# A change to a kernel

A Trainium2 kernel in raw Bass. Each change is traced through the code before it is run; then its result is given, and at the end why.

## The inputs

From the reference program:

~~~python
kernel_name = 'mk_hybrid_d4_jaxref_r8_c36e2b'
~~~

The reference program's inputs, by name, type and shape:

~~~text
L0_attn_a_hidden_states: float32 [2, 1024, 128]
L0_attn_a_Wq: float32 [128, 128]
L0_attn_a_Wk: float32 [128, 128]
L0_attn_a_Wv: float32 [128, 128]
L0_attn_a_Wb: float32 [4, 128]
L0_attn_a_conv_q_w: float32 [128, 4]
L0_attn_a_conv_k_w: float32 [128, 4]
L0_attn_a_conv_v_w: float32 [128, 4]
L0_attn_a_fir_short_filt: float32 [4, 32, 5]
L0_attn_a_fir_long_filt: float32 [4, 32, 64]
L0_attn_a_gate_W1: float32 [128, 144]
L0_attn_a_gate_b1: float32 [128]
L0_attn_a_gate_W2: float32 [4, 128]
L0_attn_a_gate_b2: float32 [4]
L0_attn_a_gate_copy_bias: float32 [4]
L0_attn_a_gate_log_temp: float32 [4]
L0_attn_a_o_norm_w: float32 [32]
L0_attn_a_Wo: float32 [128, 128]
L0_attn_b_W_in: float32 [512, 128]
L0_attn_b_conv_w: float32 [256, 4]
L0_attn_b_conv_b: float32 [256]
L0_attn_b_W_x: float32 [40, 256]
L0_attn_b_W_dt: float32 [256, 8]
L0_attn_b_b_dt: float32 [256]
L0_attn_b_A_log: float32 [256, 16]
L0_attn_b_D: float32 [256]
L0_attn_b_W_out: float32 [128, 256]
L0_ffn_ln_g: float32 [128]
L0_ffn_ln_b: float32 [128]
L0_ffn_abel_w: float32 [128, 128]
L0_ffn_abel_b: float32 [128]
L0_ffn_gate_w_moe: float32 [128, 8]
L0_ffn_gate_b_moe: float32 [8]
L0_ffn_w1: float32 [8, 128, 512]
L0_ffn_b1: float32 [8, 512]
L0_ffn_w2: float32 [8, 512, 128]
L0_ffn_b2: float32 [8, 128]
L0_ffn_gens: float32 [3, 128, 128]
L0_ffn_mix_w: float32 [256, 1]
L0_ffn_mix_b: float32 [1]
L1_attn_a_Wq: float32 [128, 128]
L1_attn_a_Wk: float32 [128, 128]
L1_attn_a_Wv: float32 [128, 128]
L1_attn_a_Wo: float32 [128, 128]
L1_attn_b_w_qk: float32 [128, 128]
L1_attn_b_w_v: float32 [128, 128]
L1_attn_b_w_out: float32 [128, 128]
L1_attn_b_b_out: float32 [128]
L1_attn_b_rotations: float32 [16, 8, 4]
L1_ffn_w1_w: float32 [512, 128]
L1_ffn_w1_s: float32 [512]
L1_ffn_w2_w: float32 [512, 128]
L1_ffn_w2_s: float32 [512]
L1_ffn_h1_w: float32 [512, 512]
L1_ffn_h1_s: float32 [512]
L1_ffn_h2_w: float32 [512, 512]
L1_ffn_h2_s: float32 [512]
L1_ffn_w3_w: float32 [128, 512]
L1_ffn_w3_s: float32 [128]
L2_attn_a_mu0: float32 [128]
L2_attn_a_W_x0: float32 [160, 128]
L2_attn_a_W_x2: float32 [128, 160]
L2_attn_a_x_bias: float32 [5, 128]
L2_attn_a_W_r: float32 [64, 128]
L2_attn_a_W_w1: float32 [64, 128]
L2_attn_a_W_w2: float32 [64, 64]
L2_attn_a_b_w2: float32 [64]
L2_attn_a_W_k: float32 [64, 128]
L2_attn_a_W_v: float32 [128, 128]
L2_attn_a_W_g: float32 [128, 128]
L2_attn_a_bonus: float32 [4, 16]
L2_attn_a_gn_weight: float32 [128]
L2_attn_a_gn_bias: float32 [128]
L2_attn_a_W_o: float32 [128, 128]
L2_attn_b_WQ: float32 [128, 128]
L2_attn_b_WK: float32 [128, 128]
L2_attn_b_WV: float32 [128, 128]
L2_ffn_router_w: float32 [128, 16]
L2_ffn_wg_r: float32 [16, 128, 32]
L2_ffn_wu_r: float32 [16, 128, 32]
L2_ffn_wd_r: float32 [16, 32, 128]
L2_ffn_wg_s: float32 [2, 128, 64]
L2_ffn_wu_s: float32 [2, 128, 64]
L2_ffn_wd_s: float32 [2, 64, 128]
L3_attn_a_queries_weight: float32 [128, 128]
L3_attn_b_Wq: float32 [128, 128]
L3_attn_b_bq: float32 [128]
L3_attn_b_Wk: float32 [128, 128]
L3_attn_b_bk: float32 [128]
L3_attn_b_Wv: float32 [128, 128]
L3_attn_b_bv: float32 [128]
L3_attn_b_Wo: float32 [128, 128]
L3_attn_b_bo: float32 [128]
L3_ffn_Wg: float32 [128, 8]
L3_ffn_W1: float32 [8, 128, 512]
L3_ffn_b1: float32 [8, 512]
L3_ffn_W2: float32 [8, 512, 128]
L3_ffn_b2: float32 [8, 128]
~~~

## The kernel

This version passes the check below. Parts that the changes do not touch are left out, as marked.

~~~python
from contextlib import ExitStack, contextmanager
import numpy as np
import concourse.bass as bass
from concourse import mybir
F32 = mybir.dt.float32
BF16 = mybir.dt.bfloat16
U32 = mybir.dt.uint32
ALU = mybir.AluOpType
ACT = mybir.ActivationFunctionType
AX = mybir.AxisListType
P = 128
D = 128
BATCH = 2
SEQ = 1024
NTOK = BATCH * SEQ
BLK = 512
NBLK = NTOK // BLK
NTILE = NTOK // P
# ... lines 19 to 41 left out
def stage(nc, *names):
    with ExitStack() as st:
        sems = [st.enter_context(nc.semaphore(n, num=STAGE_SEMS + i)) for i, n in enumerate(names)]
        yield (Programs(nc), *sems)
        if sems:
            nc.all_engine_barrier(sems_to_clear=range(STAGE_SEMS, STAGE_SEMS + len(sems)))
        else:
            nc.all_engine_barrier()
def blk(i, n=BLK):
    return slice(i * n, (i + 1) * n)
class Core:
    def __init__(self, nc):
        self.nc, self.W, self.buffers = nc, {}, 0
    def sbuf(self, scope, name, shape, dt=F32):
        self.buffers += 1
        return scope.enter_context(self.nc.sbuf_tensor(f"{name}_{self.buffers}", shape, dt))
def turned_spread(nc, out, cols, ident):
    return nc.tensor.matmul(out, cols, ident, start=True, stop=True)
def layernorm(k, src, dst, gain=None, shift=None, beside=None):
    nc, PS = k.nc, k.PS
    sq, rstd = k.lnA, k.rstd
    TB = BLK // P
    with stage(nc, "mean_ready", "centered", "squared", "var_ready", "std_ready", "rstd_ready", "spread_ready", "scaled", "pool_own") as (block, mean_ready, centered, squared, var_ready, std_ready, rstd_ready, spread_ready, scaled, pool_own):
# ... lines 65 to 106 left out
        def _(dve):
# ... lines 108 to 110 left out
            def reciprocal(b):
                dve.wait_ge(std_ready, b + 1)
                nc.vector.reciprocal(rstd[:, TB * b:TB * b + TB], rstd[:, TB * b:TB * b + TB]).then_inc(rstd_ready, 1)
            def scale(b):
# ... lines 115 to 128 left out
CAP = 256
def route_top2(k, E, router, bias_row, mode, gT, slots=None):
    nc = k.nc
    with ExitStack() as st:
        def sb(n, shape, dt=F32):
            return k.sbuf(st, n, shape, dt)
        L = sb("rt_logits", [P, NTILE, E])
        EX = sb("rt_exp", [P, NTILE, E])
        V8 = sb("rt_v8", [P, NTILE, 8])
        I8 = sb("rt_i8", [P, NTILE, 8], U32)
        IF = sb("rt_if", [P, NTILE, 2])
        SC = sb("rt_sc", [P, 8, NTILE])
        OH = sb("rt_oh", [P, 4, NTILE, E])
# ... lines 142 to 144 left out
        with stage(nc, "logits_ready", "shifted", "exp_done", "oh_done", "turned", "copied", "own_d") as (block, logits_ready, shifted, exp_done, oh_done, turned, copied, own_d):
            @block.tensor
            def _(pe):
                for t in range(NTILE):
                    mm = nc.tensor.matmul(k.PS[:, 0, t * E:(t + 1) * E], k.XN[:, blk(t, P)], router, start=True, stop=True)
                mm.then_inc(logits_ready, 1)
                pe.wait_ge(oh_done, 1)
                for q in range(kinds):
                    for b in range(NBLK):
# ... lines 154 to 157 left out
                        mm.then_inc(turned, 1)
            @block.scalar
            def _(act):
                act.wait_ge(shifted, 1)
                if mode == "softmax2":
                    nc.scalar.activation(SC[:, 3, :], SC[:, 0, :], ACT.Sigmoid)
                    nc.scalar.activation(SC[:, 2, :], SC[:, 0, :], ACT.Sigmoid, scale=-1.0).then_inc(exp_done, 1)
                else:
                    nc.scalar.activation(SC[:, 1, :], SC[:, 0, :], ACT.Exp)
                    nc.scalar.activation(EX[:, :, :], EX[:, :, :], ACT.Exp).then_inc(exp_done, 1)
            @block.vector
            def _(dve):
                own = Link(dve, own_d)
                dve.wait_ge(logits_ready, 1)
# ... lines 172 to 185 left out
                nc.vector.tensor_tensor(SC[:, 0, :], V8[:, :, 1], V8[:, :, 0], ALU.subtract).then_inc(shifted, 1)
# ... lines 187 to 190 left out
                dve.wait_ge(exp_done, 1)
# ... lines 192 to 205 left out
                for q in range(kinds):
                    for b in range(NBLK):
                        dve.wait_ge(turned, q * NBLK + b + 1)
# ... lines 209 to 226 left out
def experts(k, w1, b1, w2, b2, gT, func, acc, H, gb, tmp, tb):
    nc, PS = k.nc, k.PS
    E, C = 8, 4
    with stage(nc, "gate_spread", "gate_copied", "hid_ready", "hid_done", "out_ready", "out_used", "own_d") as (block, gate_spread, gate_copied, hid_ready, hid_done, out_ready, out_used, own_d):
        @block.tensor
        def _(pe):
            def hidden(e):
                if e >= 2:
                    pe.wait_ge(gate_copied, e - 1)
                nc.tensor.matmul(PS[:, 6 + e % 2, :], k.sel8[:, e, :], gT[0:E, bass.ds(tb, BLK)], start=True, stop=True).then_inc(gate_spread, 1)
                for c in range(C):
                    if e:
                        pe.wait_ge(hid_done, C * (e - 1) + c + 1)
                    nc.tensor.matmul(PS[:, c, :], w1[:, e, blk(c, P)], k.XN[:, bass.ds(tb, BLK)], start=True, stop=True).then_inc(hid_ready, 1)
            def out(e):
                if e >= 2:
                    pe.wait_ge(out_used, e - 1)
                for c in range(C):
                    pe.wait_ge(hid_done, C * e + c + 1)
# ... lines 246 to 253 left out
        def _(act):
            for e in range(E):
# ... lines 256 to 258 left out
                nc.scalar.activation(gb[:, e % 2, :], PS[:, 6 + e % 2, :], ACT.Identity).then_inc(gate_copied, 1)
                if e >= 2:
                    act.wait_ge(out_ready, e - 1)
                for c in range(C):
                    act.wait_ge(hid_ready, C * e + c + 1)
                    nc.scalar.activation(H[:, e % 2, c, :], PS[:, c, :], func, bias=b1[:, e, c:c + 1]).then_inc(hid_done, 1)
# ... lines 265 to 271 left out
                nc.vector.scalar_tensor_tensor(out=dst, in0=PS[:, 4 + e % 2, :], scalar=b2[:, e:e + 1], in1=gb[:, e % 2, :], op0=ALU.add, op1=ALU.mult).then_inc(out_used, 1)
                dve.wait_ge(out_used, e + 1)
                if e:
                    own(nc.vector.tensor_tensor(acc, acc, tmp, ALU.add))
def expert_buffers(k, st):
    def sb(n, shape):
        return k.sbuf(st, n, shape, F32)
    return sb("moe_H", [P, 2, 4, BLK]), sb("moe_gb", [P, 2, BLK]), sb("moe_tmp", [P, BLK]), sb("moe_acc", [P, BLK])
# ... lines 280 to 286 stand in the diff
            return k.sbuf(st, n, shape, dt)
# ... lines 288 to 354 stand in the diff
                        mm = nc.tensor.transpose(PS[:, 6 + e % 2, blk(j, P)], XS[:, e, j, :], k.ident[:, :])
                    mm.then_inc(x_turned, 1)
                def hidden(e):
                    pe.wait_ge(x_copied, e + 1)
                    for c in range(C):
                        if e:
                            pe.wait_ge(hid_done, C * (e - 1) + c + 1)
                        nc.tensor.matmul(PS[:, c, 0:CAP], W["L3_ffn_W1"][:, e, blk(c, P)], XG[:, e % 2, :], start=True, stop=True).then_inc(hid_ready, 1)
                def output(e):
                    pe.wait_ge(hid_done, C * e + C)
                    if e >= 2:
                        pe.wait_ge(y_taken, e - 1)
                    for j in range(ST):
                        for c in range(C):
                            mm = nc.tensor.matmul(PS[:, 4 + e % 2, blk(j, P)], H[:, e % 2, c, blk(j, P)], W["L3_ffn_W2"][:, e, c, :], start=(c == 0), stop=(c == C - 1))
                    mm.then_inc(y_ready, 1)
                for t in range(NTILE):
                    mm = nc.tensor.matmul(PS[:, 0, t * E:(t + 1) * E], k.XN[:, blk(t, P)], W["L3_ffn_Wg"], start=True, stop=True)
                mm.then_inc(logits_ready, 1)
                for b in range(NBLK):
                    for j in range(TB):
                        mm = nc.tensor.transpose(PS[:, 1 + b, blk(j, P)], k.XN[:, blk(TB * b + j, P)], k.ident[:, :])
                    mm.then_inc(turned, 1)
                for q in range(2):
                    pe.wait_ge(picked, q + 1)
                    rank = PS[:, 5 + q, 0:NTILE * E].rearrange("p (t e) -> p t e", e=E)
                    nc.tensor.matmul(rank, UPTO[:, :], OH[:, q, :, :], start=True, stop=False)
                    for t in range(NTILE - 1):
                        mm = nc.tensor.matmul(rank[:, t + 1:NTILE, :], ALL[:, :], OH[:, q, t:t + 1, :].to_broadcast([P, NTILE - 1 - t, E]), start=False, stop=(t == NTILE - 2))
                    mm.then_inc(ranked, 1)
                    if q == 0:
# ... lines 386 to 391 stand in the diff
                for e in range(1, E):
                    if e + 1 < E:
                        turn(e + 1)
                    hidden(e)
                    output(e - 1)
# ... lines 397 to 403 stand in the diff
                    mm.then_inc(mixed, 1)
            @block.scalar
            def _(act):
# ... lines 407 to 412 stand in the diff
                nc.scalar.activation(k.warm[:, 0:1], k.eps_col[:, 0:1], ACT.Gelu_apprx_tanh)
                for e in range(E):
                    if e >= 2:
                        act.wait_ge(y_ready, e - 1)
                    for c in range(C):
                        act.wait_ge(hid_ready, C * e + c + 1)
                        nc.scalar.activation(H[:, e % 2, c, :], PS[:, c, 0:CAP], ACT.Gelu_apprx_tanh, bias=W["L3_ffn_b1"][:, e, c:c + 1]).then_inc(hid_done, 1)
            @block.vector
# ... lines 421 to 432 stand in the diff
                    m = nc.vector.max(V8[:, t, :], L[:, t, :])
                own(m)
                for t in range(NTILE):
                    m = nc.vector.max_index(I8[:, t, :], V8[:, t, :], L[:, t, :])
                own(m)
                own(nc.vector.tensor_copy(IF[:, :, :], I8[:, :, 0:2].rearrange("p t q -> p q t")))
                io = k.iota_row[:, 0:E].unsqueeze(1).to_broadcast([P, NTILE, E])
                for q in range(2):
                    nc.vector.tensor_tensor(OH[:, q, :, :], io, IF[:, q, :].unsqueeze(2).to_broadcast([P, NTILE, E]), ALU.is_equal).then_inc(picked, 1)
                nc.vector.tensor_tensor(SC[:, 0, :], V8[:, :, 1], V8[:, :, 0], ALU.subtract).then_inc(shifted, 1)
# ... lines 443 to 474 stand in the diff
                        dve.wait_ge(hid_ready, C * (e - 1))
                    nc.vector.tensor_copy(XG[:, e % 2, :], PS[:, 6 + e % 2, 0:CAP]).then_inc(x_copied, 1)
                def take(e):
# ... lines 478 to 489 stand in the diff
                    own(nc.vector.tensor_tensor(k.X[:, blk(b)], k.X[:, blk(b)], PS[:, b, :], ALU.add))
def expm_product(k):
    nc, PS, g = k.nc, k.PS, k.W["L0_ffn_gens"]
    ORDER, SQ = 12, 4
    coef = [1.0]
    for i in range(1, ORDER + 1):
        coef.append(coef[-1] / (i * 2.0 ** SQ))
    with ExitStack() as st:
        def sb(n):
            return k.sbuf(st, n, [P, 2, 3, P], F32)
# ... lines 500 to 505 left out
        with stage(nc, "g2_ready", "g2_copied", "g4_ready", "g4_copied", "g3_ready", "summed", "horner", "square_ready", "square_copied", "last_ready", "last_copied", "turn_ready", "turn_copied", "own_d") as (block, g2_ready, g2_copied, g4_ready, g4_copied, g3_ready, summed, horner, square_ready, square_copied, last_ready, last_copied, turn_ready, turn_copied, own_d):
# ... lines 507 to 542 left out
            def _(act):
                for s in range(2):
                    act.wait_ge(g2_ready, s + 1)
                    nc.scalar.activation(G2[:, s, :, :], triple(s), ACT.Identity).then_inc(g2_copied, 1)
                for s in range(2):
                    act.wait_ge(g4_ready, s + 1)
                    nc.scalar.activation(G4[:, s, :, :], triple(2 + s), ACT.Identity).then_inc(g4_copied, 1)
                for i in range(SQ - 1):
                    act.wait_ge(square_ready, 2 * i + 2)
                    nc.scalar.activation(T[(i + 1) % 2][:, 1, :, :], triple(2 + 2 * i + 1), ACT.Identity).then_inc(square_copied, 1)
            @block.vector
            def _(dve):
# ... lines 555 to 581 left out
                for h in range(2):
                    nc.vector.tensor_copy(k.mixm[:, h, :], k.W["L0_ffn_mix_w"][:, h:h + 1].to_broadcast([P, P])).then_inc(own_d, 1)
# ... lines 584 to 587 left out
def l0_ffn(k):
    nc, PS, W = k.nc, k.PS, k.W
    with ExitStack() as st:
# ... lines 591 to 596 left out
        with nc.Fori(0, NTOK - BLK + 1, BLK) as tb:
            experts(k, W["L0_ffn_w1"], W["L0_ffn_b1"], W["L0_ffn_w2"], W["L0_ffn_b2"], k.gT, ACT.Gelu, acc[:, :], H, gb, tmp[:, :], tb)
            with stage(nc, "mixed_ready", "ab", "na", "sig", "own_d") as (block, mixed_ready, ab, na, sig, own_d):
                abel, nonab, g = AB[:, 0, :], AB[:, 1, :], AB[:, 2, :]
                @block.tensor
                def _(pe):
                    nc.tensor.matmul(PS[:, 0, :], W["L0_ffn_abel_w"], k.XN[:, bass.ds(tb, BLK)], start=True, stop=True).then_inc(mixed_ready, 1)
# ... lines 604 to 628 left out
def l1_ffn(k):
    nc, PS, W = k.nc, k.PS, k.W
    C = 4
    layernorm(k, k.X, k.XN)
    with ExitStack() as st:
        G = k.sbuf(st, "l1f_G", [P, C, BLK], F32)
# ... lines 635 to 680 left out
def l2_ffn(k):
    nc, PS, W = k.nc, k.PS, k.W
# ... lines 683 to 685 left out
    with ExitStack() as st:
        G = k.sbuf(st, "l2f_G", [P, C + 1, BLK], F32)
# ... lines 688 to 733 left out
PAIRS = {8: [(a, c) for a in range(3) for c in range(3)],
         16: [(0, 0), (0, 1), (1, 0), (1, 1), (0, 2), (2, 0)]}
def head_attention(k, pre, causal):
    nc, PS, W = k.nc, k.PS, k.W
    HALF = NT // 2
# ... lines 739 to 753 left out
    SLOTS = 3
# ... lines 755 to 757 left out
    with ExitStack() as st:
        def sb(n, shape, dt=F32):
            return k.sbuf(st, n, shape, dt)
# ... lines 761 to 787 left out
            def sb(n, shape, dt=F32):
                return k.sbuf(early, n, shape, dt)
# ... lines 790 to 917 left out
        def sb(n, shape, dt=F32):
            return k.sbuf(st, n, shape, dt)
        PT = sb("at_pt", [P, SLOTS, HG, BLK])
        OT, ON, OC = sb("at_ot", [P, 2, BLK]), sb("at_on", [P, BATCH, NT, P]), sb("at_oc", [P, 2, BLK])
        with stage(nc, "rows_ready", "s_ready", "s_maxed", "padded", "m_turned", "own_d", "m_split", "st_ready", "exp_done", "pv_done",
# ... lines 923 to 925 left out
            MISC = 7
# ... lines 927 to 1079 left out
            def _(dve):
# ... lines 1081 to 1097 left out
                def split(u, h):
# ... lines 1099 to 1101 left out
                    turned = PS[0:16, MISC, 0:P]
# ... lines 1103 to 1146 left out
def l2b(k):
    nc, PS, W = k.nc, k.PS, k.W
    with ExitStack() as st:
        def sb(n, shape, dt=F32):
            return k.sbuf(st, n, shape, dt)
# ... lines 1152 to 1155 left out
        Z, E = sb("l2b_z", [P, 2, SEQ]), sb("l2b_e", [P, 2, SEQ])
        PT = sb("l2b_pt", [P, NT, P])
# ... lines 1158 to 1163 left out
        layernorm(k, k.X, k.XN, beside=layer_constants)
# ... lines 1165 to 1275 left out
def l3a(k):
    nc, PS, W = k.nc, k.PS, k.W
    with ExitStack() as st:
        def sb(n, shape, dt=F32):
            return k.sbuf(st, n, shape, dt)
        KM = sb("l3a_km", [P, 2, 4, BLK])
        QC, XT, XM = sb("l3a_q", [P, 4, P]), sb("l3a_xt", [P, 4, P]), sb("l3a_xm", [P, 4, 4, P])
        PT = sb("l3a_pt", [P, 2, 4, 4, P])
        S = sb("l3a_s", [P, P])
# ... lines 1285 to 1299 left out
        layernorm(k, k.X, k.XN, beside=layer_constants)
# ... lines 1301 to 1400 left out
def l0b(k):
    nc, PS, W = k.nc, k.PS, k.W
    NS, R = 16, 8
    with ExitStack() as st:
        def sb(n, shape, dt=F32):
            return k.sbuf(st, n, shape, dt)
# ... lines 1407 to 1409 left out
        BC, BCP, LOW = sb("mb_bc", [3 * 32, SEQ]), sb("mb_bcp", [3 * 32, SEQ], BF16), sb("mb_low", [3 * 32, SEQ], BF16)
# ... lines 1411 to 1420 left out
        layernorm(k, k.X, k.XN, beside=layer_constants)
# ... lines 1422 to 1594 left out
def head_constants(k, pool, own, out, scale, size=32):
    own(pool.memset(out, scale))
    v = out.rearrange("p (h d) -> p h d", d=size)
    own(pool.affine_select(out=v, in_=v, compare_op=ALU.is_ge, fill=0.0, base=0, pattern=[[-size, P // size], [0, size]], channel_multiplier=1))
    own(pool.affine_select(out=v, in_=v, compare_op=ALU.is_ge, fill=0.0, base=size - 1, pattern=[[size, P // size], [0, size]], channel_multiplier=-1))
def l2a(k):
    nc, PS, W = k.nc, k.PS, k.W
    DK = 16
    pre = "L2_attn_a_"
    with ExitStack() as st:
        def sb(n, shape, dt=F32):
            return k.sbuf(st, n, shape, dt)
        XS = sb("rw_x", [P, 1 + SEQ])
        DX, XX, XP, XP5 = sb("rw_dx", [P, SEQ]), sb("rw_xx", [P, 5, SEQ]), sb("rw_xp", [P, SEQ]), sb("rw_xp5", [32, SEQ])
        RKD = sb("rw_rkd", [P, 3, SEQ])
        HM, LOW = sb("rw_hm", [P, 3, SEQ], BF16), sb("rw_low", [P, 3, SEQ], BF16)
        T64 = sb("rw_t64", [64, SEQ])
        V, G = sb("rw_v", [P, SEQ]), sb("rw_g", [P, SEQ])
        KV, SS, SR = sb("rw_kv", [P, 2, SEQ]), sb("rw_ss", [P, 1 + SEQ]), sb("rw_sr", [P, 2, SEQ])
# ... lines 1614 to 1627 left out
        layernorm(k, k.X, k.XN, beside=layer_constants)
# ... lines 1629 to 1800 left out
def l0a(k):
    nc, PS, W = k.nc, k.PS, k.W
    pre = "L0_attn_a_"
    CH, CHUNKS = 32, BLK // 32
    TURNS = NTOK // 64
    PADC, PADV = 3, 64
    PIECE, SLOTS = 4, 4
# ... lines 1808 to 1810 left out
    with ExitStack() as st:
        def sb(n, shape, dt=F32):
            return k.sbuf(st, n, shape, dt)
# ... lines 1814 to 1831 left out
        KK = part(12288, NTOK)
# ... lines 1833 to 1840 left out
        KB, Q = KBQ[:, 0, :], KBQ[:, 1, :]
        G, OD, S = Q, KB, KK
# ... lines 1843 to 1850 left out
        PT = ARENA[:, 20608:20608 + 4096].rearrange("p (a b c d) -> p a b c d", a=2, b=2, c=2)
# ... lines 1852 to 1874 left out
        layernorm(k, k.X, k.XN, beside=layer_constants)
        with stage(nc, "exp_done", "taps_spread", "p_ready", "in_done", "beta_done", "v_done", "tap_done", "silu_done", "squared", "sum_ready", "log_done", "root_done", "norm_done", "own_d") as (block, exp_done, taps_spread, p_ready, in_done, beta_done, v_done, tap_done, silu_done, squared, sum_ready, log_done, root_done, norm_done, own_d):
# ... lines 1877 to 1879 left out
            def _(pe):
                def project(u):
# ... lines 1882 to 1886 left out
                    def values():
# ... lines 1888 to 1891 left out
                        for j in (3, 2, 1, 0):
                            first = 0 if u % 2 else 3 - j
                            at = u * BLK - (3 - j)
# ... lines 1895 to 1925 left out
            def _(act):
                def heads(u):
                    for n in range(2):
                        act.wait_ge(p_ready, 4 * u + n + (1 if u < 2 else 3))
                        at = PADC + u % 2 * BLK
# ... lines 1931 to 1973 left out
            def _(dve):
                own = Link(dve, own_d)
                def conv(u):
                    w = W[pre + "conv"]
                    for j in range(4):
                        for n, dst in enumerate((Q[:, blk(u)], KK[:, blk(u)])):
                            at = u % 2 * BLK + j
# ... lines 1981 to 2039 left out
        with stage(nc, "made", "fixed", "copied", "turned", "window_done", "slot0_in", "slot1_in", "slot2_in", "slot3_in", "ks_ready", "s_done", "o_taken", "fir_ready", "fir_done", "stored0", "stored1", "back_in") as (block, made, fixed, copied, turned, window_done, slot0_in, slot1_in, slot2_in, slot3_in, ks_ready, s_done, o_taken, fir_ready, fir_done, stored0, stored1, back_in):
# ... lines 2041 to 2046 left out
            OUT, GROUP = 128, 4
# ... lines 2048 to 2075 left out
            def _(pe):
# ... lines 2077 to 2110 left out
                def windows(s):
                    if s >= 2:
                        pe.wait_ge(window_done, s - 1)
                    for j in range(4):
                        b = 4 * s + j
                        at = b % (TURNS // 2) * 64
                        mm = nc.tensor.transpose(PS[:, 6 + s % 2, blk(j, P)], VP[:, b // (TURNS // 2), at:at + P], k.ident[:, :])
                    mm.then_inc(turned, 1)
                def outputs(n):
# ... lines 2120 to 2125 left out
                    for b in range(2):
                        at = out_at(i) + b * GROUP * CH + n % GROUP * CH
# ... lines 2128 to 2271 left out
        with stage(nc, "sq_done", "s_ready", "msq_done", "st_done", "sta_done", "h_ready", "h_done", "l_ready", "lt_done", "t_ready", "shifted", "exp_done", "w_done", "b_ready", "wt_done", "x_ready", "x_taken", "o_done", "o2_done", "r_ready", "ln_done", "rr_done", "or_done", "y_ready", "y_done", "own_d") as (block, sq_done, s_ready, msq_done, st_done, sta_done, h_ready, h_done, l_ready, lt_done, t_ready, shifted, exp_done, w_done, b_ready, wt_done, x_ready, x_taken, o_done, o2_done, r_ready, ln_done, rr_done, or_done, y_ready, y_done, own_d):
            t64 = lambda x: x.rearrange("p (b t) -> p b t", t=64)
            TILES = BLK // P
# ... lines 2275 to 2280 left out
            def _(pe):
# ... lines 2282 to 2319 left out
                def back(u):
# ... lines 2321 to 2411 left out
            def _(dve):
# ... lines 2413 to 2445 left out
                def scale(u):
# ... lines 2447 to 2473 left out
def l1b(k):
    nc, PS, W = k.nc, k.PS, k.W
    pre = "L1_attn_b_"
    NHEAD, NHASH, NBIN, HALF = 8, 8, 16, NT // 2
# ... lines 2478 to 2480 left out
    with ExitStack() as st:
        def sb(n, shape, dt=F32):
            return k.sbuf(st, n, shape, dt)
# ... lines 2484 to 2495 left out
        RQ, base = sb("ls_rq", [P, 2, HALF, HG]), sb("ls_base", [P, 2])
# ... lines 2497 to 2509 left out
        with ExitStack() as early:
            def sb(n, shape, dt=F32):
                return k.sbuf(early, n, shape, dt)
            CUT3, REST = sb("ls_cut3", [P, 4, 3, BLK], BF16), sb("ls_rest", [P, 2, BLK])
            EQ, OH = sb("ls_eq", [P, 3, 64, 8]), sb("ls_oh", [P, 2, 64, 8])
            MX, CD = sb("ls_mx", [P, 2, 64]), sb("ls_cd", [P, 2, 64])
            SQ, KN, RW = sb("ls_sq", [P, BLK]), sb("ls_kn", [P, BLK]), sb("ls_rw", [P, BLK])
            SS, RT, RK = sb("ls_ss", [P, 32]), sb("ls_rt", [P, 32]), sb("ls_rk", [P, 32])
            HM, W8 = sb("ls_hm", [P, NHEAD]), sb("ls_w8", [P, 8])
            RB = k.lnA[:, 0:BLK].rearrange("p (h n k) -> p h n k", h=NHEAD, n=NHASH)
            QC = k.lnA[:, BLK:3 * BLK].rearrange("p (a n) -> p a n", a=2)
# ... lines 2521 to 2752 left out
        def sb(n, shape, dt=F32):
            return k.sbuf(st, n, shape, dt)
        QH, KH = sb("ls_qh", [P, 2, HG, SEQ], BF16), sb("ls_kh", [P, 2, HG, SEQ], BF16)
        own_slots = sb("ls_pt", [P, OWN_SLOTS, 2 * BLK])
        PT = [own_slots[:, n, :] for n in range(OWN_SLOTS)] + [k.XN[:, 0:SEQ], k.XN[:, SEQ:NTOK], k.lnA[:, 0:SEQ], k.lnA[:, SEQ:NTOK]]
        SLOTS = len(PT)
# ... lines 2759 to 2761 left out
        with stage(nc, "scanned", "base_ready", "based", "val_done", "bin_ready", "rows_ready", "rows_done", "away", "kh_done", "shifted", "qh_done", "s_ready", "pen_done", "s_free", "m_turned", "m_split",
# ... lines 2763 to 2765 left out
            MISC, VALUES = 7, 6
# ... lines 2767 to 3039 left out
            def _(dve):
# ... lines 3041 to 3059 left out
                def split(u, h):
# ... lines 3061 to 3063 left out
                    turned = PS[0:16, MISC, 0:P]
# ... lines 3065 to 3091 left out
                for u in range(UNITS):
# ... lines 3093 to 3109 left out
                    for y in range(ITEMS):
# ... lines 3111 to 3113 left out
                        nc.vector.scalar_tensor_tensor(out=PT[n % SLOTS], in0=PT[n % SLOTS], scalar=3e38, in1=wide(2 * (y % 2)), op0=ALU.min, op1=ALU.mult).then_inc(p_done, 1)
# ... lines 3115 to 3176 left out
def weight_views(k, place, group):
    at = 0
# ... lines 3179 to 3196 left out
def await_loads(k, sem, count):
    with stage(k.nc) as (block,):
# ... lines 3199 to 3201 left out
def constants(k, st):
    nc = k.nc
    def sb(n, shape, dt=F32):
        return k.sbuf(st, n, shape, dt)
    k.ident = sb("ident", [P, P])
# ... lines 3207 to 3210 left out
    k.iota_row = sb("iota_row", [P, 16])
# ... lines 3212 to 3218 left out
    def attention_constants(pool, own):
        own(pool.memset(k.zeros16[:, :], 0.0))
        own(pool.memset(k.identb[:, :], 0.0))
        own(pool.affine_select(out=k.identb[:, :], in_=k.identb[:, :], compare_op=ALU.not_equal, fill=1.0, base=0, pattern=[[-1, P]], channel_multiplier=1))
        own(pool.memset(k.head_row[:, :], 0.0))
        own(pool.affine_select(out=k.head_row[:, :], in_=k.head_row[:, :], compare_op=ALU.not_equal, fill=1.0, base=0, pattern=[[-32, 4]], channel_multiplier=1))
    k.more.append(attention_constants)
    k.identb = sb("identb", [P, P], BF16)
    with stage(nc, "own_p") as (block, own_p):
        @block.gpsimd
        def _(pool):
            own = Link(pool, own_p)
            own(pool.memset(k.ident[:, :], 0.0))
            own(pool.affine_select(out=k.ident[:, :], in_=k.ident[:, :], compare_op=ALU.not_equal, fill=1.0, base=0, pattern=[[-1, P]], channel_multiplier=1))
            own(pool.memset(k.mean_mat[:, :], 1.0 / D))
            own(pool.memset(k.eps_col[:, :], EPS))
            own(pool.iota(k.iota_row[:, :], [[1, 16]], base=0, channel_multiplier=0, allow_small_or_imprecise_dtypes=True))
            own(pool.memset(k.sel8[:, :, :], 0.0))
            own(pool.affine_select(out=k.sel8[:, :, :], in_=k.sel8[:, :, :], compare_op=ALU.not_equal, fill=1.0, base=0, pattern=[[-1, 8], [0, P]], channel_multiplier=1))
            own(pool.memset(k.sel16[:, :, :], 0.0))
            own(pool.affine_select(out=k.sel16[:, :, :].rearrange("e c (q r) -> e c q r", r=32), in_=k.sel16[:, :, :].rearrange("e c (q r) -> e c q r", r=32),
                                   compare_op=ALU.not_equal, fill=1.0, base=0, pattern=[[-4, 4], [-1, 4], [0, 32]], channel_multiplier=1))
            for f in k.more:
                f(pool, own)
SUBLAYERS = ["l0a", "l0_ffn", "l0b", "l0_ffn", "l1a", "l1_ffn", "l1b", "l1_ffn",
             "l2a", "l2_ffn", "l2b", "l2_ffn", "l3a", "l3_ffn", "l3b", "l3_ffn"]
# ... lines 3245 to 3251 stand in the diff
        k.X = k.sbuf(st, "X", [P, NTOK])
        k.XN = k.sbuf(st, "XN", [P, NTOK])
        k.lnA = k.sbuf(st, "lnA", [P, NTOK])
        k.ffn_place = k.sbuf(st, "ffn_place", [P, FFN_COLS])
# ... lines 3256 to 3265 stand in the diff
            @block.sync
            def _(sp):
                sp.dma_start(places["L0"][:, :], ins["small_L0"]).then_inc(gens_loaded, 16)
                for b in range(NBLK):
                    sp.dma_start(k.X[:, blk(b)], ins["x"][:, blk(b)]).then_inc(small_loaded, 16)
                for g in SMALL_W:
                    if g != "L0":
                        sp.dma_start(places[g][:, :], ins["small_" + g]).then_inc(small_loaded, 16)
# ... lines 3274 to 3281 left out
        for i in range(first, last):
# ... lines 3283 to 3285 left out
            with ExitStack() as layer:
                if name.endswith("ffn"):
                    k.gT = k.sbuf(layer, "gates", [16, NTOK])
# ... lines 3289 to 3291 left out
        with stage(nc, "stored") as (block, stored):
            @block.sync
            def _(sp):
                for b in range(NBLK):
                    sp.dma_start(out[:, blk(b)], k.X[:, blk(b)]).then_inc(stored, 16)
                sp.wait_ge(stored, 16 * NBLK)
def layout(inputs):
# ... lines 3299 to 3301 left out
    r = {"x": i["L0_attn_a_hidden_states"].reshape(NTOK, D).T}
# ... lines 3303 to 3310 left out
    r["L0_ffn_gens"] = np.stack([g.transpose(1, 0, 2), g.transpose(2, 0, 1)], axis=1)
    for a, w1, w2 in (("L0_ffn_", "w1", "w2"), ("L3_ffn_", "W1", "W2")):
        r[a + w1] = i[a + w1].transpose(1, 0, 2).reshape(P, -1)
        r[a + w2] = i[a + w2].reshape(8, 4, P, D).transpose(2, 0, 1, 3).reshape(P, -1)
        r[a + "b1"] = i[a + "b1"].reshape(8, 4, P).transpose(2, 0, 1)
        r[a + "b2"] = i[a + "b2"].T
    r["L3_ffn_b2"] = np.broadcast_to(i["L3_ffn_b2"], (P, 8, D))
# ... lines 3318 to 3378 left out
    def pack(group):
        o = np.zeros((P, pack_columns(group)), np.float32)
        at = 0
# ... lines 3382 to 3400 left out
~~~

## The check

Each version is built for the chip and then run in the instruction-level simulator with its race detector on. The run must end, and the outputs must be finite and agree with the reference within bounds. A version can fail by a data race, a semaphore race, a deadlock, NaN or inf, wrong values, a read of memory that it has not written, or a refusal by the build. The simulator fills memory that was never written with NaN and refuses most reads of bytes that still belong to an earlier tile.

## Change 1, to the kernel above

~~~diff
--- before.py
+++ after.py
@@ -280,7 +280,7 @@
 def l3_ffn(k):
     nc, PS, W = k.nc, k.PS, k.W
     E, C, ST = 8, 4, CAP // P
-    SLOTS, PAIRS = E * CAP, 2 * NTILE
+    TILES, PAIRS = E * ST, 2 * NTILE
     TB = BLK // P
     with ExitStack() as st:
         def sb(n, shape, dt=F32):
@@ -288,67 +288,84 @@
         L, EX = sb("mr_logits", [P, NTILE, E]), sb("mr_exp", [P, NTILE, E])
         V8, I8 = sb("mr_v8", [P, NTILE, 8]), sb("mr_i8", [P, NTILE, 8], U32)
         IF, OH = sb("mr_if", [P, 2, NTILE]), sb("mr_oh", [P, 2, NTILE, E], BF16)
-        RK, SC = sb("mr_rk", [P, NTILE, E]), sb("mr_sc", [P, 8, NTILE])
-        R, S, KEEP, GATE = sb("mr_r", [P, 2, NTILE]), sb("mr_s", [P, 2, NTILE]), sb("mr_keep", [P, 2, NTILE]), sb("mr_gate", [P, 2, NTILE])
+        RK, SC = sb("mr_rk", [P, 2, NTILE, E]), sb("mr_sc", [P, 6, NTILE])
+        R, HALF, LOW = sb("mr_r", [P, 2, NTILE]), sb("mr_half", [P, 2, NTILE]), sb("mr_low", [P, 2, NTILE])
+        TILE, GONE = sb("mr_tile", [P, 2, NTILE]), sb("mr_gone", [P, 2, NTILE])
+        KEEP, GATE = sb("mr_keep", [P, 2, NTILE]), sb("mr_gate", [P, 2, NTILE])
         SEEN = sb("mr_seen", [P, E])
-        TO, FROM = sb("mr_to", [P, PAIRS], U32), sb("mr_from", [P, PAIRS], U32)
         UPTO, ALL = sb("mr_upto", [P, P], BF16), sb("mr_all", [P, P], BF16)
-        SPARE, ROW = sb("mr_spare", [P, 2, NTILE]), sb("mr_row", [P, 1])
+        PLACES, NAMES, ROW = sb("mr_places", [P, P], BF16), sb("mr_names", [P, 2, NTILE]), sb("mr_row", [P, 1])
+        SPARE = sb("mr_spare", [P, TILES])
+        INPLACE = sb("mr_inplace", [P, 2, NTILE, P], BF16)
+        INTILE, PAYLOAD = sb("mr_intile", [P, 2, NTILE, TILES], BF16), sb("mr_payload", [P, 2, NTILE, 2, TILES], BF16)
+        WHOSE, OVER, EMPTY = sb("mr_whose", [P, TILES]), sb("mr_over", [P, TILES]), sb("mr_empty", [P, TILES])
+        FROM, TO = sb("mr_from", [P, TILES], U32), sb("mr_to", [P, TILES], U32)
         XT = sb("mx_t", [P, NTILE, D])
         XS, XG = sb("mx_s", [P, E, ST, D]), sb("mx_g", [P, 2, CAP])
         H, Y = sb("mx_h", [P, 2, C, CAP]), sb("mx_y", [P, E, ST, D])
         YG, DG = sb("mx_yg", [P, 2, NTILE, D]), sb("mx_dg", [P, 2, NTILE, P])
-        fresh = k.scattered_count == 0
-        slot_x, slot_y, scattered, back = k.slot_x, k.slot_y, k.scattered, k.back
-        out_base, back_base = k.scattered_count, k.back_count
-        k.scattered_count += 16 * PAIRS
-        k.back_count += 16 * 2 * TB
+        fresh = k.filled_count == 0
+        x_rows, y_rows, filled, fetched = k.x_rows, k.y_rows, k.filled, k.fetched
+        fill_base, fetch_base = k.filled_count, list(k.fetched_count)
+        k.filled_count += 16 * TILES
+        for e in range(E):
+            k.fetched_count[e] += 16 * ST
         def tables(pool, own):
             own(pool.memset(ALL[:, :], 1.0))
             own(pool.memset(UPTO[:, :], 1.0))
             own(pool.affine_select(out=UPTO[:, :], in_=UPTO[:, :], compare_op=ALU.is_ge, fill=0.0, base=0, pattern=[[1, P]], channel_multiplier=-1))
-            own(pool.iota(SPARE[:, :, :].rearrange("p a b -> p (a b)"), [[P, PAIRS]], base=SLOTS, channel_multiplier=1, allow_small_or_imprecise_dtypes=True))
+            own(pool.iota(PLACES[:, :], [[1, P]], base=1, channel_multiplier=0, allow_small_or_imprecise_dtypes=True))
+            own(pool.iota(NAMES[:, :, :].rearrange("p a b -> p (a b)"), [[1, PAIRS]], base=1, channel_multiplier=0, allow_small_or_imprecise_dtypes=True))
             own(pool.iota(ROW[:, :], [[1, 1]], base=0, channel_multiplier=1, allow_small_or_imprecise_dtypes=True))
+            own(pool.iota(SPARE[:, :], [[P, TILES]], base=2 * NTOK + P, channel_multiplier=1, allow_small_or_imprecise_dtypes=True))
             if fresh:
-                own(pool.memset(XS[:, :, :, :], 0.0))
+                own(pool.memset(YG[:, :, :, :], 0.0))
         layernorm(k, k.X, k.XN, beside=tables)
-        with stage(nc, "cleared", "logits_ready", "shifted", "exp_done", "picked", "ranked", "counted", "placed", "turned", "rows_copied",
-                   "slots_01", "slots_23", "slots_45", "slots_67", "x_turned", "x_copied", "hid_ready", "hid_done", "y_ready", "y_taken",
-                   "y_stored", "diag_made", "mixed", "own_d") as (
-                       block, cleared, logits_ready, shifted, exp_done, picked, ranked, counted, placed, turned, rows_copied,
-                       slots_01, slots_23, slots_45, slots_67, x_turned, x_copied, hid_ready, hid_done, y_ready, y_taken,
-                       y_stored, diag_made, mixed, own_d):
-            loaded = (slots_01, slots_23, slots_45, slots_67)
+        with stage(nc, "cleared", "logits_ready", "shifted", "exp_done", "picked", "ranked", "counted", "in_tile", "in_place", "named", "found", "placed", "turned", "rows_copied",
+                   "rows_stored", "x_turned", "x_copied", "hid_ready", "hid_done", "y_ready", "y_taken",
+                   "diag_made", "block_0", "block_1", "block_2", "block_3", "mixed", "own_d") as (
+                       block, cleared, logits_ready, shifted, exp_done, picked, ranked, counted, in_tile, in_place, named, found, placed, turned, rows_copied,
+                       rows_stored, x_turned, x_copied, hid_ready, hid_done, y_ready, y_taken,
+                       diag_made, block_0, block_1, block_2, block_3, mixed, own_d):
+            back = (block_0, block_1, block_2, block_3)
             @block.sync
             def _(sp):
+                for b in range(NBLK):
+                    sp.wait_ge(rows_copied, b + 1)
+                    sp.dma_start(x_rows[blk(b), :].rearrange("(t p) d -> p t d", p=P), XT[:, TB * b:TB * b + TB, :]).then_inc(rows_stored, 16)
                 if fresh:
-                    sp.dma_start(slot_x[0:SLOTS, :].rearrange("(j p) d -> p j d", p=P), XS[:, :, :, :].rearrange("p e j d -> p (e j) d")).then_inc(cleared, 16)
-                sp.wait_ge(scattered, out_base + 16 * PAIRS)
-                for e in range(E):
-                    sp.dma_start(XS[:, e, :, :], slot_x[blk(e, CAP), :].rearrange("(j p) d -> p j d", p=P)).then_inc(loaded[e // 2], 16)
-                for e in range(E):
-                    sp.wait_ge(y_taken, e + 1)
-                    sp.dma_start(slot_y[blk(e, CAP), :].rearrange("(j p) d -> p j d", p=P), Y[:, e, :, :]).then_inc(y_stored, 16)
+                    for q in range(2):
+                        sp.dma_start(y_rows[blk(q, NTOK), :].rearrange("(t p) d -> p t d", p=P), YG[:, q, :, :]).then_inc(cleared, 16)
+                sp.wait_ge(filled, fill_base + 16 * TILES)
+                for b in range(NBLK):
+                    for q in range(2):
+                        sp.dma_start(YG[:, q, TB * b:TB * b + TB, :], y_rows[q * NTOK + b * BLK:q * NTOK + (b + 1) * BLK, :].rearrange("(t p) d -> p t d", p=P)).then_inc(back[b], 16)
             @block.gpsimd
             def _(pool):
+                def fetch(e):
+                    for j in range(ST):
+                        at = ST * e + j
+                        pool.indirect_dma_start(out=XS[:, e, j, :], out_offset=None, in_=x_rows[:, :], in_offset=bass.IndirectOffsetOnAxis(ap=FROM[:, at:at + 1], axis=0)).then_inc(fetched[e], 16)
+                def fill(e):
+                    pool.wait_ge(y_taken, e + 1)
+                    for j in range(ST):
+                        at = ST * e + j
+                        pool.indirect_dma_start(out=y_rows[:, :], out_offset=bass.IndirectOffsetOnAxis(ap=TO[:, at:at + 1], axis=0), in_=Y[:, e, j, :], in_offset=None).then_inc(filled, 16)
+                pool.wait_ge(rows_stored, 16 * NBLK)
+                pool.wait_ge(placed, 1)
+                fetch(0)
+                fetch(1)
+                fetch(2)
                 if fresh:
-                    pool.wait_ge(cleared, 16)
-                pool.wait_ge(rows_copied, NBLK)
-                for q in range(2):
-                    pool.wait_ge(placed, q + 1)
-                    for t in range(NTILE):
-                        at = q * NTILE + t
-                        pool.indirect_dma_start(out=slot_x[:, :], out_offset=bass.IndirectOffsetOnAxis(ap=TO[:, at:at + 1], axis=0), in_=XT[:, t, :], in_offset=None).then_inc(scattered, 16)
-                pool.wait_ge(y_stored, 16 * E)
-                for b in range(NBLK):
-                    for t in range(TB * b, TB * b + TB):
-                        for q in range(2):
-                            at = q * NTILE + t
-                            pool.indirect_dma_start(out=YG[:, q, t, :], out_offset=None, in_=slot_y[:, :], in_offset=bass.IndirectOffsetOnAxis(ap=FROM[:, at:at + 1], axis=0)).then_inc(back[b], 16)
+                    pool.wait_ge(cleared, 32)
+                for e in range(E):
+                    if e + 3 < E:
+                        fetch(e + 3)
+                    fill(e)
             @block.tensor
             def _(pe):
                 def turn(e):
-                    pe.wait_ge(loaded[e // 2], 32)
+                    pe.wait_ge(fetched[e], fetch_base[e] + 16 * ST)
                     if e >= 2:
                         pe.wait_ge(x_copied, e - 1)
                     for j in range(ST):
@@ -386,6 +403,13 @@
                         for t in range(NTILE):
                             mm = nc.tensor.matmul(PS[:, 7, 0:E], ALL[:, :], OH[:, 0, t, :], start=(t == 0), stop=(t == NTILE - 1))
                         mm.then_inc(counted, 1)
+                whose = PS[:, 0, 0:2 * TILES].rearrange("p (a b) -> p a b", b=TILES)
+                for q in range(2):
+                    pe.wait_ge(named, 2 * q + 2)
+                    for t in range(NTILE):
+                        pe.wait_ge(in_place, NTILE * q + t + 1)
+                        mm = nc.tensor.matmul(whose, INPLACE[:, q, t, :], PAYLOAD[:, q, t, :, :], start=(q == 0 and t == 0), stop=(q == 1 and t == NTILE - 1))
+                mm.then_inc(found, 1)
                 turn(0)
                 turn(1)
                 hidden(0)
@@ -397,7 +421,7 @@
                 output(E - 1)
                 pe.wait_ge(diag_made, 1)
                 for b in range(NBLK):
-                    pe.wait_ge(back[b], back_base + 16 * 2 * TB)
+                    pe.wait_ge(back[b], 32)
                     for j in range(TB):
                         for q in range(2):
                             mm = nc.tensor.matmul(PS[:, b, blk(j, P)], YG[:, q, TB * b + j, :], DG[:, q, TB * b + j, :], start=(q == 0), stop=(q == 1))
@@ -407,6 +431,9 @@
                 for b in range(NBLK):
                     act.wait_ge(turned, b + 1)
                     nc.scalar.activation(XT[:, TB * b:TB * b + TB, :].rearrange("p a b -> p (a b)"), PS[:, 1 + b, :], ACT.Identity).then_inc(rows_copied, 1)
+                for q in range(2):
+                    act.wait_ge(in_tile, q + 1)
+                    nc.scalar.activation(PAYLOAD[:, q, :, 0, :], INTILE[:, q, :, :], ACT.Identity, scale=ROW[:, 0:1]).then_inc(named, 1)
                 act.wait_ge(shifted, 2)
                 nc.scalar.activation(SC[:, 1, :], SC[:, 0, :], ACT.Exp)
                 nc.scalar.activation(EX[:, :, :], EX[:, :, :], ACT.Exp).then_inc(exp_done, 1)
@@ -421,12 +448,18 @@
             def _(dve):
                 own = Link(dve, own_d)
                 def place(q):
-                    own(nc.vector.tensor_reduce(R[:, q, :], RK[:, :, :], AX.X, ALU.add))
-                    nc.vector.tensor_scalar(KEEP[:, q, :], R[:, q, :], float(CAP), None, ALU.is_le)
-                    own(nc.vector.scalar_tensor_tensor(out=S[:, q, :], in0=IF[:, q, :], scalar=float(CAP), in1=R[:, q, :], op0=ALU.mult, op1=ALU.add))
-                    own(nc.vector.scalar_tensor_tensor(out=SC[:, 6, :], in0=S[:, q, :], scalar=-1.0, in1=SPARE[:, q, :], op0=ALU.add, op1=ALU.subtract))
-                    own(nc.vector.tensor_tensor(SC[:, 6, :], SC[:, 6, :], KEEP[:, q, :], ALU.mult))
-                    nc.vector.tensor_tensor(TO[:, blk(q, NTILE)], SC[:, 6, :], SPARE[:, q, :], ALU.add).then_inc(placed, 1)
+                    own(nc.vector.tensor_reduce(R[:, q, :], RK[:, q, :, :], AX.X, ALU.add))
+                    own(nc.vector.tensor_scalar(HALF[:, q, :], R[:, q, :], float(P), None, ALU.is_gt))
+                    nc.vector.tensor_scalar(GONE[:, q, :], R[:, q, :], float(CAP), 64.0, ALU.is_gt, ALU.mult)
+                    own(nc.vector.scalar_tensor_tensor(out=TILE[:, q, :], in0=IF[:, q, :], scalar=float(ST), in1=HALF[:, q, :], op0=ALU.mult, op1=ALU.add))
+                    nc.vector.scalar_tensor_tensor(out=LOW[:, q, :], in0=HALF[:, q, :], scalar=-float(P), in1=R[:, q, :], op0=ALU.mult, op1=ALU.add)
+                    own(nc.vector.tensor_tensor(TILE[:, q, :], TILE[:, q, :], GONE[:, q, :], ALU.add))
+                    nc.vector.tensor_tensor(INTILE[:, q, :, :], k.iota_row[:, 0:TILES].unsqueeze(1).to_broadcast([P, NTILE, TILES]), TILE[:, q, :].unsqueeze(2).to_broadcast([P, NTILE, TILES]), ALU.is_equal).then_inc(in_tile, 1)
+                    for t in range(NTILE):
+                        nc.vector.tensor_scalar(INPLACE[:, q, t, :], PLACES[:, :], LOW[:, q, t:t + 1], None, ALU.is_equal).then_inc(in_place, 1)
+                        if t == 0:
+                            dve.wait_ge(in_tile, q + 1)
+                            nc.vector.tensor_tensor(PAYLOAD[:, q, :, 1, :], INTILE[:, q, :, :], NAMES[:, q, :].unsqueeze(2).to_broadcast([P, NTILE, TILES]), ALU.mult).then_inc(named, 1)
                 dve.wait_ge(logits_ready, 1)
                 own(nc.vector.tensor_copy(L[:, :, :], PS[:, 0, 0:NTILE * E].rearrange("p (t e) -> p t e", e=E)))
                 for t in range(NTILE):
@@ -443,32 +476,22 @@
                 nc.vector.tensor_tensor(EX[:, :, :], L[:, :, :], V8[:, :, 0:1].to_broadcast([P, NTILE, E]), ALU.subtract).then_inc(shifted, 1)
                 dve.wait_ge(picked, 2)
                 dve.wait_ge(ranked, 1)
-                own(nc.vector.tensor_tensor(RK[:, :, :], PS[:, 5, 0:NTILE * E].rearrange("p (t e) -> p t e", e=E), OH[:, 0, :, :], ALU.mult))
+                own(nc.vector.tensor_tensor(RK[:, 0, :, :], PS[:, 5, 0:NTILE * E].rearrange("p (t e) -> p t e", e=E), OH[:, 0, :, :], ALU.mult))
                 place(0)
                 dve.wait_ge(counted, 1)
                 own(nc.vector.tensor_scalar(SEEN[:, :], PS[:, 7, 0:E], float(CAP), None, ALU.min))
                 dve.wait_ge(ranked, 2)
-                own(nc.vector.tensor_tensor(RK[:, :, :], PS[:, 6, 0:NTILE * E].rearrange("p (t e) -> p t e", e=E), SEEN[:, :].unsqueeze(1).to_broadcast([P, NTILE, E]), ALU.add))
-                own(nc.vector.tensor_tensor(RK[:, :, :], RK[:, :, :], OH[:, 1, :, :], ALU.mult))
-                dve.wait_ge(placed, 1)
+                own(nc.vector.tensor_tensor(RK[:, 1, :, :], PS[:, 6, 0:NTILE * E].rearrange("p (t e) -> p t e", e=E), SEEN[:, :].unsqueeze(1).to_broadcast([P, NTILE, E]), ALU.add))
+                own(nc.vector.tensor_tensor(RK[:, 1, :, :], RK[:, 1, :, :], OH[:, 1, :, :], ALU.mult))
                 place(1)
-                for q in range(2):
-                    own(nc.vector.tensor_scalar(SC[:, 7, :], S[:, q, :], ROW[:, 0:1], -1.0, ALU.subtract, ALU.add))
-                    own(nc.vector.tensor_tensor(SC[:, 7, :], SC[:, 7, :], KEEP[:, q, :], ALU.mult))
-                    own(nc.vector.tensor_scalar(FROM[:, blk(q, NTILE)], SC[:, 7, :], ROW[:, 0:1], None, ALU.add))
-                dve.wait_ge(exp_done, 1)
-                own(nc.vector.tensor_reduce(SC[:, 4, :], EX[:, :, :], AX.X, ALU.add))
-                own(nc.vector.reciprocal(SC[:, 2, :], SC[:, 4, :]))
-                own(nc.vector.tensor_tensor(SC[:, 3, :], SC[:, 1, :], SC[:, 2, :], ALU.mult))
-                own(nc.vector.scalar_tensor_tensor(out=SC[:, 5, :], in0=SC[:, 2, :], scalar=1e-9, in1=SC[:, 3, :], op0=ALU.add, op1=ALU.add))
-                own(nc.vector.reciprocal(SC[:, 5, :], SC[:, 5, :]))
-                for q in range(2):
-                    own(nc.vector.tensor_tensor(SC[:, 2 + q, :], SC[:, 2 + q, :], SC[:, 5, :], ALU.mult))
-                    own(nc.vector.tensor_tensor(GATE[:, q, :], SC[:, 2 + q, :], KEEP[:, q, :], ALU.mult))
-                for t in range(NTILE):
-                    for q in range(2):
-                        m = nc.vector.tensor_scalar(DG[:, q, t, :], k.ident[:, :], GATE[:, q, t:t + 1], None, ALU.mult)
-                m.then_inc(diag_made, 1)
+                dve.wait_ge(found, 1)
+                own(nc.vector.tensor_copy(EMPTY[:, :], PS[:, 0, TILES:2 * TILES]))
+                own(nc.vector.scalar_tensor_tensor(out=WHOSE[:, :], in0=EMPTY[:, :], scalar=float(P), in1=PS[:, 0, 0:TILES], op0=ALU.mult, op1=ALU.add))
+                own(nc.vector.tensor_scalar(OVER[:, :], WHOSE[:, :], float(NTOK + P), -float(NTOK), ALU.is_ge, ALU.mult))
+                own(nc.vector.scalar_tensor_tensor(out=OVER[:, :], in0=WHOSE[:, :], scalar=-float(P), in1=OVER[:, :], op0=ALU.add, op1=ALU.add))
+                nc.vector.tensor_scalar(FROM[:, :], OVER[:, :], 0.0, None, ALU.max)
+                own(nc.vector.scalar_tensor_tensor(out=EMPTY[:, :], in0=EMPTY[:, :], scalar=0.0, in1=SPARE[:, :], op0=ALU.is_equal, op1=ALU.mult))
+                nc.vector.scalar_tensor_tensor(out=TO[:, :], in0=WHOSE[:, :], scalar=-float(P), in1=EMPTY[:, :], op0=ALU.add, op1=ALU.add).then_inc(placed, 1)
                 def copy_slots(e):
                     dve.wait_ge(x_turned, e + 1)
                     if e >= 2:
@@ -478,12 +501,30 @@
                     dve.wait_ge(y_ready, e + 1)
                     nc.vector.tensor_tensor(Y[:, e, :, :], PS[:, 4 + e % 2, 0:CAP].rearrange("p (a b) -> p a b", b=D),
                                             W["L3_ffn_b2"][:, e, :].unsqueeze(1).to_broadcast([P, ST, D]), ALU.add).then_inc(y_taken, 1)
+                def diagonals(e):
+                    for t in range(2 * e, 2 * e + 2):
+                        for q in range(2):
+                            m = nc.vector.tensor_scalar(DG[:, q, t, :], k.ident[:, :], GATE[:, q, t:t + 1], None, ALU.mult)
+                    if e == E - 1:
+                        m.then_inc(diag_made, 1)
+                dve.wait_ge(exp_done, 1)
+                own(nc.vector.tensor_reduce(SC[:, 4, :], EX[:, :, :], AX.X, ALU.add))
+                own(nc.vector.reciprocal(SC[:, 2, :], SC[:, 4, :]))
+                own(nc.vector.tensor_tensor(SC[:, 3, :], SC[:, 1, :], SC[:, 2, :], ALU.mult))
+                own(nc.vector.scalar_tensor_tensor(out=SC[:, 5, :], in0=SC[:, 2, :], scalar=1e-9, in1=SC[:, 3, :], op0=ALU.add, op1=ALU.add))
+                own(nc.vector.reciprocal(SC[:, 5, :], SC[:, 5, :]))
+                for q in range(2):
+                    nc.vector.tensor_scalar(KEEP[:, q, :], R[:, q, :], float(CAP), None, ALU.is_le)
+                    own(nc.vector.tensor_tensor(SC[:, 2 + q, :], SC[:, 2 + q, :], SC[:, 5, :], ALU.mult))
+                    own(nc.vector.tensor_tensor(GATE[:, q, :], SC[:, 2 + q, :], KEEP[:, q, :], ALU.mult))
                 copy_slots(0)
                 copy_slots(1)
+                diagonals(0)
                 for e in range(1, E):
                     if e + 1 < E:
                         copy_slots(e + 1)
                     take(e - 1)
+                    diagonals(e)
                 take(E - 1)
                 for b in range(NBLK):
                     dve.wait_ge(mixed, b + 1)
@@ -3245,7 +3286,7 @@
 def program(nc, ins, out, first=0, last=16):
     k = Core(nc)
     k.ins, k.ffn_count = ins, 0
-    k.scattered_count = k.back_count = 0
+    k.filled_count, k.fetched_count = 0, [0] * 8
     run = {"l0a": l0a, "l0b": l0b, "l1a": l1a, "l1b": l1b, "l2a": l2a, "l2b": l2b, "l3a": l3a, "l3b": l3b,
            "l0_ffn": l0_ffn, "l1_ffn": l1_ffn, "l2_ffn": l2_ffn, "l3_ffn": l3_ffn}
     with ExitStack() as st:
@@ -3256,10 +3297,10 @@
         k.PS = st.enter_context(nc.psum_tensor("PS", [P, 8, BLK], F32))
         k.ffn_loaded = st.enter_context(nc.semaphore("ffn_loaded"))
         small_loaded = st.enter_context(nc.semaphore("small_loaded"))
-        k.scattered = st.enter_context(nc.semaphore("scattered"))
-        k.back = [st.enter_context(nc.semaphore(f"back_{b}")) for b in range(NBLK)]
-        k.slot_x = nc.dram_tensor("slot_x", (8 * CAP + 2 * NTOK, D), F32).ap()
-        k.slot_y = nc.dram_tensor("slot_y", (8 * CAP, D), F32).ap()
+        k.filled = st.enter_context(nc.semaphore("filled"))
+        k.fetched = [st.enter_context(nc.semaphore(f"fetched_{i}")) for i in range(8)]
+        k.x_rows = nc.dram_tensor("x_rows", (NTOK, D), F32).ap()
+        k.y_rows = nc.dram_tensor("y_rows", (2 * NTOK + 40 * P, D), F32).ap()
         places = {g: k.sbuf(st, "small_" + g, [P, pack_columns(group)]) for g, group in SMALL_W.items()}
         gens_loaded = st.enter_context(nc.semaphore("gens_loaded"))
         with stage(nc) as (block,):
~~~

### Trace

1. Hunks in order.
 - Header: `SLOTS` becomes `TILES = E * ST` = 16.
 - Buffers: RK gains a q axis and SC shrinks to 6. HALF, LOW, TILE, GONE, PLACES, NAMES, INPLACE, INTILE, PAYLOAD, WHOSE, OVER and EMPTY are new. FROM and TO become [P, 16] U32.
 - Globals: `filled`, eight `fetched`, `x_rows` and `y_rows` replace the scattered/slot set.
 - Tables and semaphores: new iotas, a YG memset, and `in_tile`, `in_place`, `named`, `found`, `rows_stored`, `block_0..3`.
 - sync: stores rows, clears y_rows, loads YG. gpsimd: `fetch` and `fill`.
 - PE: `whose` matmuls in bank 0, then `found`. ACT: the first half of PAYLOAD. DVE: a new `place`, index arithmetic, a moved gate section, `diagonals`.

2. Are the names exact and in range? NAMES is 16q+t+1, at most 32; ROW is at most 127; PLACES is 1..128. All are integers that bf16 holds. R is 1-based. R=128 gives HALF 0, LOW 128; R=129 gives HALF 1, LOW 1; R=257 gives GONE 64, so TILE matches none of iota 0..15. Each kept (tile, place) has one owner, so each sum has one nonzero term. WHOSE is 128·name+row, and minus P it is q·2048+128t+row. The `OVER` line subtracts 2048 for q=1, which gives the token.

3. And the empty places? EMPTY=0 gives WHOSE=0, OVER=-128, and the `ALU.max` gives FROM 0. TO is -128+SPARE, with SPARE base 4096+128, so 4096+128·at+p, at most 6143. `y_rows` has 4096+5120 = 9216 rows. In bounds, and the scatter rows are unique.

4. Are the DVE chains ordered? In `place`, HALF goes through `own`; GONE has no increment, but the following `own` on TILE waits for a later DVE instruction. The skill page on PSUM calls the VectorE queue strict FIFO, so GONE precedes the wait. LOW is likewise covered by the second `own` on TILE. FROM is covered by the `own` on EMPTY before TO's `placed`. Link's body is left out; its uses show increment and wait. KEEP is covered by the `own` on SC before GATE.

5. Is bank 0 free for `whose`? The logits copy to L reads bank 0 before `place(0)`, and PE waits on `in_place` before its first `whose` matmul. Later `hidden(0)` writes bank 0 after `x_copied` 1, which DVE gives after reading `whose` in the WHOSE line. The rank banks 5 and 6 and count bank 7 are read before `placed`, hence before any fetch and `turn`. No conflict remains in these banks. Each index instruction takes at most one PSUM operand: `WHOSE` reads EMPTY from SBUF and PS once.

6. Who meets `named`? Increments:
 - ACT: `nc.scalar.activation(PAYLOAD[:, q, :, 0, :], ...).then_inc(named, 1)` after `act.wait_ge(in_tile, q + 1)`. Call these A0 and A1.
 - DVE: `nc.vector.tensor_tensor(PAYLOAD[:, q, :, 1, :], ...).then_inc(named, 1)` at t=0. Call these D0 and D1.
 The waiter is PE: `pe.wait_ge(named, 2 * q + 2)`, so 2 for q=0 and 4 for q=1. For q=0 the intended pair is A0+D0. Can another pair give 2?
 - A0+A1: A1 needs `in_tile` 2, which DVE issues in `place(1)`, after D0 on its FIFO queue. That leaves D0 done too. Harmless.
 - D0+D1: D1 comes in `place(1)`. What must DVE pass to reach it? After D0 it issues 15 more INPLACE, then waits `counted` 1, `ranked` 2 and `in_tile` 2. `counted` and `ranked` are PE increments, issued before PE reaches the `named` wait. `in_tile` is DVE's own. None is from ACT.

7. Does anything else hold D1 behind A0? The printed DVE lines between wait on `picked` (DVE's own), `ranked`, `counted` and own links; the first DVE wait on ACT is `exp_done`, after `found`. On PE, the rank loops wait only on `picked`. On ACT, before A0 stand four copies, each waiting `turned`, of 512 columns. An ACT that runs late lets `named` read 2 from D0 and D1 alone. PE would then pass with A0 not complete.

8. What follows at PE? It goes on to `pe.wait_ge(in_place, 1)`, which DVE met long before, and the matmul reads `PAYLOAD[:, 0, 0, :, :]`, including half 0 that A0 writes. Nothing else orders that read after A0: `in_place` is DVE only, and DVE never waits for A0. So one wait is met by increments from two engines, and D1 is not ordered after the wait. For q=1, 4 needs all four increments, so that wait is sound; q=0 is not. In an ordinary schedule A0 finishes early, since place(1) needs many DVE ops, so values would probably come out right; the ordering fault is in the structure.

9. Remaining places.
 - Pool: fetch 0, 1, 2, then fetch(3), fill(0). `turn(3)` runs in PE's e=2 trip, after output(0), so y_taken 1 arrives without it; the last trip fills e=7 after `take(7)`. No cycle.
 - ACT waits `in_tile` 2 before the Exp, and DVE waits `exp_done` only after `found`: no cycle.
 - `cleared` 32 comes from two DMAs and is a full count. `rows_stored` 64 is the full count of four; `filled` 256 is all sixteen; `back[b]` 32 is both. `fetched[e]` 32 is both halves, with the base copied by `list` before the addition.
 - YG: the clearing DMAs read it, Pool waits `cleared` before fill, and sync reloads it only after `filled`. Ordered. Undelivered rows hold zeros or finite old values, and KEEP zeroes their gate.
 - SBUF growth is mainly INPLACE 8192 bytes, PAYLOAD 2048 and INTILE 1024; the total cannot be formed. The stage has 28 names; the base STAGE_SEMS is left out.

10. Weighing: arithmetic, bounds, banks and DMA counts close. `named` does not: `wait_ge(named, 2)` accepts D0+D1 in place of A0+D0, with no order between D1 and the wait. A race checker that follows ordering rather than timing should report this on any schedule, as a semaphore race. The dependent PAYLOAD read would be a data race by consequence, ranked second. The forecast is a semaphore race on `named`.

Verdict before the run: it fails with a semaphore race (chance of passing: 14 in 100).

### Result

The version failed with a semaphore race.

~~~text
SemaphoreRace: DVE (I-24058) increments semaphore 229:named from 2 to 3 and is not ordered after PE (I-23597)'s wait for it >= 2, which can be met by Activation (I-23884) (incremented it to 2) and also by this update: on hardware the wait may pass after either.
~~~

## Trying a fix

Steps 6 to 8 found it. PE I-23597 is `pe.wait_ge(named, 2 * q + 2)` at q=0; Activation I-23884 is A0, the increment to 2; DVE I-24058 is D1, taking `named` from 2 to 3. `named` needs one producer, with DVE's half covered by `in_place`.

~~~diff
--- before.py
+++ after.py
@@ -406,5 +406,5 @@
                 whose = PS[:, 0, 0:2 * TILES].rearrange("p (a b) -> p a b", b=TILES)
                 for q in range(2):
-                    pe.wait_ge(named, 2 * q + 2)
+                    pe.wait_ge(named, q + 1)
                     for t in range(NTILE):
                         pe.wait_ge(in_place, NTILE * q + t + 1)
@@ -457,8 +457,8 @@
                     nc.vector.tensor_tensor(INTILE[:, q, :, :], k.iota_row[:, 0:TILES].unsqueeze(1).to_broadcast([P, NTILE, TILES]), TILE[:, q, :].unsqueeze(2).to_broadcast([P, NTILE, TILES]), ALU.is_equal).then_inc(in_tile, 1)
                     for t in range(NTILE):
-                        nc.vector.tensor_scalar(INPLACE[:, q, t, :], PLACES[:, :], LOW[:, q, t:t + 1], None, ALU.is_equal).then_inc(in_place, 1)
                         if t == 0:
                             dve.wait_ge(in_tile, q + 1)
-                            nc.vector.tensor_tensor(PAYLOAD[:, q, :, 1, :], INTILE[:, q, :, :], NAMES[:, q, :].unsqueeze(2).to_broadcast([P, NTILE, TILES]), ALU.mult).then_inc(named, 1)
+                            nc.vector.tensor_tensor(PAYLOAD[:, q, :, 1, :], INTILE[:, q, :, :], NAMES[:, q, :].unsqueeze(2).to_broadcast([P, NTILE, TILES]), ALU.mult)
+                        nc.vector.tensor_scalar(INPLACE[:, q, t, :], PLACES[:, :], LOW[:, q, t:t + 1], None, ALU.is_equal).then_inc(in_place, 1)
                 dve.wait_ge(logits_ready, 1)
                 own(nc.vector.tensor_copy(L[:, :, :], PS[:, 0, 0:NTILE * E].rearrange("p (t e) -> p t e", e=E)))
~~~

`named` now counts A0 and A1 alone, in ACT order. D0 and D1 precede the first `in_place` increment of their q, so PE's waits for 1 and 17 cover them, as `diag_made` covers earlier diagonals. No semaphore or buffer is added, and no wait can close a cycle. The remaining risk is a fault in the indirect DMAs or index arithmetic that the first report hid; the trace found none there, so passing is likely. Chance of passing: 84 in 100.

The patched version passed the check.

The run confirms that each half of `PAYLOAD` now has its own ordered count. It does not confirm a chip, since the patched version was not run on one. The patch cures the fault and keeps the whole change. It gives up the first INPLACE compare of each q standing between the INTILE line and `dve.wait_ge(in_tile, q + 1)`. The printed `l3_ffn` lines show no other semaphore incremented by two engines.

## Why change 1 failed

The rule behind the message: an increment that a wait for at least a count did not count, and by which it can also be met, must be ordered after the wait, or after the increments that the wait counted. D1 was ordered after neither the wait nor A0. In the patch, A1 may come before PE's wait for 1, but it is ordered after A0, which that wait counts. Before the change DVE alone computed `TO` and alone incremented `placed`, so no wait summed two engines here.

A chip could be harmed: the architecture page of the Trainium skill says engines synchronize only through semaphores. With ACT late, two DVE increments release PE to read `PAYLOAD[:, 0, :, 0, :]` unwritten or old. That order was not run.

The trace in hindsight. Steps 6 to 8 decided it: the pair of two DVE increments meets the wait for 2, and no DVE wait before `found` comes from ACT.

Step 7 slips in naming `picked` among the waits between: `dve.wait_ge(picked, 2)` stands before `place(0)`, so it is not between D0 and D1. Its conclusion is unchanged.

Steps 4 and 9 leaned on the unprinted body of `Link` and base of STAGE_SEMS, and step 9 could not total the space. The patched version adds no buffer and no semaphore, and its passing run settles the doubt over space and semaphore count in the simulator's build.

To carry over. When increments of one semaphore that no order joins, such as those of two engines, are waited for as a sum, list every set of increments that reaches the count, including those of a later loop trip. Then look for what orders each increment outside the intended set after the wait, or after the increments that the wait counts.
